# Three bottleneck blocks, two with deformable convolution, then a non-local block

A Trainium2 kernel in raw Bass, and a series of changes to it. Each change is traced through the code, then its result is given.

The kernel runs hand-placed programs on the sync, GpSimd, vector, scalar and tensor queues, ordered against one another only by semaphores. In each deformable block (`b` 0 and 1) the scalar engine writes the features to `feat`, the tensor engine transposes them into PSUM, and the scalar and vector engines copy them to `feat_t`. The sync queue stores `feat_t` as a DRAM table whose row for a pixel holds that pixel and the one an image row below it. Seven of the nine taps are gathered from that table by GpSimd into the ring `G` and weighted by the vector engine with `corner_w`; the last two, the dense taps, are built from `feat` by matmuls with interpolation matrices `S`. Counts such as `s_pad`, `s_tr`, `s_tab`, `s_gather` and `s_gw` order each producer against its consumer and guard the PSUM banks that are used again.

## The inputs

The reference program's inputs, by name, type and shape:

~~~text
x: float32 [1, 256, 32, 32]
L0_conv_mask: float32 [1, 4, 8, 8]
L0_conv_w1: float32 [64, 64, 1, 1]
L0_conv_w2: float32 [64, 16, 3, 3]
L0_conv_w3: float32 [256, 16, 1, 1]
L1_conv_w1: float32 [64, 256, 1, 1]
L1_conv_gn1_scale: float32 [64]
L1_conv_gn1_bias: float32 [64]
L1_conv_w_off: float32 [27, 64, 3, 3]
L1_conv_b_off: float32 [27]
L1_conv_w2: float32 [64, 64, 3, 3]
L1_conv_gn2_scale: float32 [64]
L1_conv_gn2_bias: float32 [64]
L1_conv_w3: float32 [256, 64, 1, 1]
L1_conv_gn3_scale: float32 [256]
L1_conv_gn3_bias: float32 [256]
L2_conv_w1: float32 [64, 256, 1, 1]
L2_conv_b1: float32 [64]
L2_conv_w_off: float32 [18, 64, 3, 3]
L2_conv_b_off: float32 [18]
L2_conv_w2: float32 [64, 64, 3, 3]
L2_conv_b2: float32 [64]
L2_conv_w3: float32 [256, 64, 1, 1]
L2_conv_b3: float32 [256]
L3_conv_theta_w: float32 [16, 256]
L3_conv_theta_b: float32 [16]
L3_conv_phi_w: float32 [16, 256]
L3_conv_phi_b: float32 [16]
L3_conv_g_w: float32 [16, 256]
L3_conv_g_b: float32 [16]
L3_conv_w_w: float32 [256, 16]
L3_conv_w_b: float32 [256]
L3_conv_bn_gamma: float32 [256]
L3_conv_bn_beta: float32 [256]
~~~

## The kernel

This version passes the check below. Parts that the changes do not touch are left out, as marked.

~~~python
from contextlib import ExitStack
import concourse.bass as bass
from concourse import mybir
F32 = mybir.dt.float32
F32R = mybir.dt.float32r
I32 = mybir.dt.int32
ALU = mybir.AluOpType
ACT = mybir.ActivationFunctionType
P = 128
C = 256
CT = C // P
H = W = 32
N = H * W
HALF = N // 2
TILES = N // P
ROWS = P // W
HID = 64
TAPS = 9
DENSE = 2
GTAPS = TAPS - DENSE
PAIRS = GTAPS // 2
CHUNKS = DENSE * TILES
PARTS = [(0, 4), (4, GTAPS)]
UNITS = len(PARTS) * TILES
IDLE = [13, 6, 14, 8, 12, 8, 10, 2, 6, 2, 4, 2, 3, 3, 1, 1]
LAG = 2
BESIDE = [0, 0, 1, 1, 2, 1, 1, 2, 1, 1, 2, 1, 1, 2, 0, 0]
RESIDUAL = [1, 0, 1, 2]
AHEAD = 2
FIRST_TAP_ENDS = [sum(BESIDE[:u + 1]) >= TILES for u in range(UNITS)].index(True)
PREPARE = [(-1, -1, -1), (3, FIRST_TAP_ENDS - AHEAD, 5)]
HRING = 3
SRING = 4
CORNERS = 4
PATCH = CORNERS * HID
PW = W + 2
GROUPS0 = 4
G0 = HID // GROUPS0
D = 16
EPS = 1e-5
MAGIC = 1.5 * 2.0 ** 23
SLOT = 32
RING = 5
FIRST = [("w1c", CT * G0), ("w1m", CT * GROUPS0), ("mask", 64), ("w2c", TAPS * G0),
         ("w2m", GROUPS0), ("w3c", HID), ("w3m", GROUPS0), ("ident", P)]
SECOND = [("g2", P), ("g8", P), ("base", 3 * TILES * TAPS), ("dbase", 3 * CHUNKS), ("sel", 3 * DENSE), ("ramp", W + P),
          ("b1w1", CT * HID), ("b1off", TAPS * 27), ("b1boff", 27), ("b1w2", (PAIRS + 1) * HID), ("b1wd", DENSE * HID), ("b1w3", C),
          ("gn1s", 1), ("gn1b", 1), ("gn2s", 1), ("gn2b", 1), ("gn3s", CT), ("gn3b", CT),
          ("b2w1", CT * HID), ("b2off", TAPS * 18), ("b2boff", 18), ("b2w2", (PAIRS + 1) * HID), ("b2wd", DENSE * HID), ("b2w3", C),
          ("b2b1", 1), ("b2b2", 1), ("b2b3", CT),
          ("tpgw", CT * 4 * D), ("pgb", 2 * D), ("thb", 1), ("www", C),
          ("bns", CT), ("bnb", CT)]
B_C1 = 0
B_OM = 2
B_ST = [2, 3]
B_SMALL = 3
B_OFF = 4
B_V = 0
B_D = [4, 5]
B_Y = 6
B_C3 = 4
def width(fields):
    return sum(n for _, n in fields)
def conv_chain(nc, x_in, first_in, second_in, wb_in, out):
    with ExitStack() as ctx:
        def sb(name, shape, dt=F32):
            return ctx.enter_context(nc.sbuf_tensor(name, shape, dt))
        def sem(name):
            return ctx.enter_context(nc.semaphore(name))
# ... lines 70 to 77 left out
        for tile, fields in ((first, FIRST), (second, SECOND)):
            at = 0
            for name, n in fields:
                fld[name] = tile[:, at:at + n]
                at += n
        ident = fld["ident"]
        mask_x = sb("mask_x", [HID, 8, W])
        mask = sb("mask", [P, N])
        w1bd = sb("w1bd", [P, CT, GROUPS0, G0])
        w2s = sb("w2s", [P, TAPS, 2, HID], F32R)
        w3bd = sb("w3bd", [HID, GROUPS0, HID])
        feat = sb("feat", [HID, N + W])
        split = sb("split", [P, PW, PW], F32R)
        offw = [sb(f"offw{b}", [P, TAPS, 4, SLOT], F32R) for b in range(2)]
        om_sb = sb("om_sb", [2 * SLOT, N])
        om_split = sb("om_split", [P, N], F32R)
        m0 = sb("m0", [P, N])
        hid = 3 * [sb("hid", [HID, N])]
        feat_t = sb("feat_t", [P, TILES, 2, HID])
        bias_pos = [sb(f"bias_pos{b}", [P, 3, TILES, TAPS]) for b in range(2)]
        pos = sb("pos", [P, 3, TILES * TAPS])
        low = sb("low", [P, 2, TILES * TAPS])
        row_y = sb("row_y", [P, TILES * TAPS])
        dist = sb("dist", [P, 2, TILES * TAPS])
        absd = sb("absd", [P, 2, 2, TILES * TAPS])
        hat = sb("hat", [P, 2, 2, TILES * TAPS])
        sig = sb("sig", [P, TILES * TAPS])
        corner_w = sb("corner_w", [P, TILES * TAPS * CORNERS])
        hat_m = sb("hat_m", [P, 2, TILES * TAPS])
        idx = [sb(f"idx{b}", [P, TILES * TAPS], I32) for b in range(2)]
        G = sb("G", [P, RING, GTAPS, PATCH])
        GW = sb("GW", [P, CORNERS, GTAPS, HID])
        GA = sb("GA", [P, 2, GTAPS, HID])
        GS = sb("GS", [P, 2, GTAPS, HID])
# ... lines 112 to 114 left out
        V = sb("V", [P, TILES, DENSE, HID])
# ... lines 116 to 124 left out
        S = [S_own[:], x0[:, 0, :], x0[:, 1, :], mask[:]]
# ... lines 126 to 135 left out
        half_neg = sb("half_neg", [P, CT])
        pgT = feat[0:2 * D]
        pg = sb("pg", [P, TILES, 2 * D])
        th = sb("th", [2 * D, N])
        mt = sb("mt", [D, D])
        at_w = sb("at_w", [D + 1, C])
        ps = ctx.enter_context(nc.psum_tensor("ps", [P, 8, 512], F32))
        table = [nc.dram_tensor(f"table{b}", (N // 2, 2, P), F32, kind="Internal").ap()
# ... lines 144 to 152 left out
        s_c1 = [sem(f"s_c1_{b}") for b in range(3)]
        s_pad = [sem(f"s_pad{b}") for b in range(3)]
        s_hi = [sem(f"s_hi{b}") for b in range(3)]
        s_lo = [sem(f"s_lo{b}") for b in range(3)]
# ... lines 157 to 173 left out
        s_ftA, s_ftD = sem("s_ftA"), sem("s_ftD")
        s_tab = [sem(f"s_tab{b}") for b in range(2)]
        s_pos, s_idx, s_dist, s_abs = sem("s_pos"), sem("s_idx"), sem("s_dist"), sem("s_abs")
        s_hat, s_sig, s_w4 = sem("s_hat"), sem("s_sig"), sem("s_w4")
        s_gather = [[[sem(f"s_gather{b}_{t}_{part}") for part in range(len(PARTS))]
                     for t in range(TILES)] for b in range(2)]
        s_gw = sem("s_gw")
# ... lines 181 to 206 left out
        def half(ap, h):
            return ap[:, h * HALF:(h + 1) * HALF]
        def half_rows(h):
            return slice(1 + h * H // 2, 1 + (h + 1) * H // 2)
        def as_rows(ap):
            return ap.rearrange("p (y x) -> p y x", x=W)
        def quarter(m, h):
            return ps[:, B_C3 + 2 * m + h, :]
        def chunks_at(u):
            return range(sum(BESIDE[:u]), sum(BESIDE[:u + 1]))
        def prepared_at(u, b):
            return [(i, axis) for i in range(DENSE) for axis in range(3 - b)
                    if PREPARE[i][axis] == u]
        QUARTERS = [(h, m) for h in range(2) for m in range(CT)]
        LAST_QUARTERS = [(0, 1), (0, 0), (1, 0), (1, 1)]
        order = [(b, i, axis, h) for b in range(2) for i in range(DENSE)
                 for axis in range(0, 3 - b, 2) for h in range(2)]
        def turn(*which):
            return order.index(which) % len(B_D), order.index(which) // len(B_D)
        def table_rows(tab, part):
            rows = tab.rearrange("r s e -> (r s) e").rearrange("(t p) e -> p t e", p=P)
            return rows[:, part * TILES // 2:(part + 1) * TILES // 2, :]
        def table_source(part):
            return (feat_t[:, part * TILES // 2:(part + 1) * TILES // 2]
                    .rearrange("p t s e -> p t (s e)"))
        @block.sync
        def _(sp):
            sp.dma_start(first[:], first_in).then_inc(s_first, 16)
            sp.dma_start(x0[:, 1, :], x_in[1]).then_inc(s_x[1], 16)
            sp.dma_start(second[:], second_in).then_inc(s_second, 16)
            sp.dma_start(at_w[D:D + 1, :], wb_in).then_inc(s_wb, 16)
            for b in range(2):
                sp.wait_ge(s_ftA, b + 1)
                sp.dma_start(table_rows(table[b], 0), table_source(0)).then_inc(s_tab[b], 16)
                sp.wait_ge(s_ftD, b + 1)
                sp.dma_start(table_rows(table[b], 1), table_source(1)).then_inc(s_tab[b], 16)
            for h, m in QUARTERS:
                sp.wait_ge(s_yo[m], h + 1)
                sp.dma_start(half(out[m], h), half(yo[:, m, :], h)).then_inc(s_out, 16)
            sp.wait_ge(s_out, 16 * len(QUARTERS))
        @block.gpsimd
        def _(pool):
            pool.memset(zeros[:], 0.0).then_inc(s_zero, 1)
            pool.memset(split[:].bitcast(F32), 0.0).then_inc(s_const, 1)
            for b in range(2):
                pool.memset(offw[b][:].bitcast(F32), 0.0).then_inc(s_const, 1)
            pool.memset(feat[:, N:], 0.0).then_inc(s_const, 1)
            pool.memset(half_neg[:], -0.5).then_inc(s_const, 1)
            pool.memset(th[:], 1.0).then_inc(s_const, 1)
            def power(norm, p, m):
                pool.wait_ge(s_var, norm)
                pool.tensor_tensor(rstd[0:p, 0:m], var[0:p, 0:m], half_neg[0:p, 0:m],
                                   ALU.pow).then_inc(s_pow, 1)
            def gathers(b):
                pool.wait_ge(s_tab[b], 32)
                for t in range(TILES):
                    done = b * TILES + t
                    if t % (TILES // 2) == 0:
                        pool.wait_ge(s_idx, 2 * b + t // (TILES // 2) + 1)
                    if done >= RING:
                        pool.wait_ge(s_gw, len(PARTS) * (done - RING + 1))
                    for k in range(GTAPS):
                        n = t * TAPS + k
                        pool.indirect_dma_start(
                            out=G[:, done % RING, k, :], out_offset=None, in_=table[b],
                            in_offset=bass.IndirectOffsetOnAxis(ap=idx[b][:, n:n + 1], axis=1),
                        ).then_inc(s_gather[b][t][int(k >= PARTS[1][0])], 16)
            power(1, HID, 1)
            gathers(0)
            power(2, HID, 1)
            power(3, P, CT)
            gathers(1)
            power(4, P, CT)
        @block.vector
        def _(dve):
            steps = [0]
            bias_steps = [0]
            def then(ins):
                steps[0] += 1
                ins.then_inc(s_d, 1)
                dve.wait_ge(s_d, steps[0])
            def channel_stats(norm, p, m):
                for i in range(m):
                    then(dve.bn_aggr(mv[0:p, i, :], st[0:p, i, :, :].rearrange("p a b -> p (a b)")))
                for i in range(m):
                    ins = dve.scalar_tensor_tensor(out=mv[0:p, i, 1:2], in0=mv[0:p, i, 0:1],
                                                   scalar=mv[0:p, i, 0:1], in1=mv[0:p, i, 1:2],
                                                   op0=ALU.mult, op1=ALU.add)
                    ins.then_inc(s_mv, 1) if i == m - 1 else then(ins)
            def scale_bias(norm, p, m, mean, gamma, beta):
                then(dve.tensor_scalar(nb[0:p, 0:m], mean, -1.0, None, ALU.mult))
                dve.wait_ge(s_pow, norm)
                then(dve.tensor_tensor(sc[0:p, 0:m], rstd[0:p, 0:m], gamma, ALU.mult))
                for i in range(m):
                    dve.scalar_tensor_tensor(out=nb[0:p, i:i + 1], in0=nb[0:p, i:i + 1],
                                             scalar=sc[0:p, i:i + 1], in1=beta[:, i:i + 1],
                                             op0=ALU.mult, op1=ALU.add).then_inc(s_sb, 1)
                bias_steps[0] += m
                dve.wait_ge(s_sb, bias_steps[0])
            def group_norm(norm, p, m, gamma, beta):
                dve.wait_ge(s_gm, norm)
                then(dve.tensor_copy(gm[0:p, 0:m, :],
                                     ps[0:p, B_OM, 0:2 * m].rearrange("p (m s) -> p m s", s=2)))
                for i in range(m):
                    then(dve.scalar_tensor_tensor(out=var[0:p, i:i + 1], in0=gm[0:p, i, 0:1],
                                                  scalar=gm[0:p, i, 0:1], in1=gm[0:p, i, 1:2],
                                                  op0=ALU.mult, op1=ALU.subtract))
                dve.tensor_scalar(var[0:p, 0:m], var[0:p, 0:m], -1.0, EPS, ALU.mult,
                                  ALU.add).then_inc(s_var, 1)
                scale_bias(norm, p, m, gm[0:p, 0:m, 0], gamma, beta)
            dve.wait_ge(s_first, 16)
            w1c = fld["w1c"].rearrange("p (t o) -> p t o", t=CT)
            w1m = fld["w1m"].rearrange("p (t g) -> p t g", t=CT)
            dve.tensor_tensor(w1bd[:], w1c[:, :, None, :].to_broadcast([P, CT, GROUPS0, G0]),
                              w1m[:, :, :, None].to_broadcast([P, CT, GROUPS0, G0]),
                              ALU.mult).then_inc(s_wbd, 1)
            then(dve.tensor_copy(mask_x[:].rearrange("p y (x r) -> p (y x) r", r=4),
                                 fld["mask"][0:HID, :, None].to_broadcast([HID, 64, 4])))
            then(dve.tensor_copy(mask[0:HID].rearrange("p (y r x) -> p y r x", r=4, x=W),
                                 mask_x[:, :, None, :].to_broadcast([HID, 8, 4, W])))
# ... lines 327 to 332 left out
            dve.tensor_tensor(w2s[:, :, 1], w2, w2s[:, :, 0].bitcast(F32),
                              ALU.subtract).then_inc(s_wbd, 1)
            dve.tensor_tensor(w3bd[:], fld["w3c"][0:HID, None, :].to_broadcast([HID, GROUPS0, HID]),
                              fld["w3m"][0:HID, :, None].to_broadcast([HID, GROUPS0, HID]),
                              ALU.mult).then_inc(s_wbd, 1)
            dve.wait_ge(s_const, 6)
            for h in range(2):
                dve.wait_ge(s_c1[0], h + 1)
                then(dve.tensor_tensor(half(m0[0:HID], h), ps[0:HID, B_C1 + h, :],
                                       half(mask[0:HID], h), ALU.mult))
                dve.scalar_tensor_tensor(out=half(m0[0:HID], h), in0=half(m0[0:HID], h), scalar=0.0,
# ... lines 344 to 353 left out
            dve.tensor_copy(sel[:].rearrange("p d a q -> p (d a) q"),
                            fld["sel"][:, :, None].to_broadcast([P, 3 * DENSE, P])).then_inc(s_sel, 1)
            dve.tensor_copy(ramp[:], fld["ramp"][0:1, :]).then_inc(s_sel, 1)
            dbase = fld["dbase"].rearrange("p (a d t) -> p a d t", a=3, d=DENSE)
            def offset_operands(b):
                bo = fld[f"b{b + 1}boff"].rearrange("p (a k) -> p a k", k=TAPS)
                dve.tensor_tensor(dbias[b][:, 0:3 - b], dbase[:, 0:3 - b],
                                  bo[:, 0:3 - b, GTAPS:, None].to_broadcast([P, 3 - b, DENSE, TILES]),
                                  ALU.add).then_inc(s_dbias, 1)
                n = (3 - b) * TAPS
                for a in range(3 - b):
                    dve.tensor_tensor(bias_pos[b][:, a], base[:, a],
                                      bo[:, a, None, :].to_broadcast([P, TILES, TAPS]),
                                      ALU.add).then_inc(s_bpos, 1)
                w = fld[f"b{b + 1}off"].rearrange("p (t o) -> p t o", o=n)
# ... lines 369 to 379 left out
            for q, (h, m) in enumerate(QUARTERS):
                if m:
                    dve.wait_ge(s_c3[0], q + 1)
                    dve.tensor_scalar(half(x1[:, m, :], h), quarter(m, h), 0.0, None,
                                      ALU.max).then_inc(s_xd[0], 1)
            offset_operands(1)
            def split_image(b):
                for h in range(2):
                    rows = slice(1 + h * H // 2, 1 + (h + 1) * H // 2)
                    src = as_rows(half(feat, h))
                    dve.wait_ge(s_pad[b], h + 1)
                    hi = split[0:HID, rows, 1:1 + W]
                    dve.tensor_copy(hi, src).then_inc(s_hi[b], 1)
                    dve.wait_ge(s_hi[b], h + 1)
                    dve.tensor_tensor(split[HID:P, rows, 1:1 + W], src, hi.bitcast(F32),
                                      ALU.subtract).then_inc(s_lo[b], 1)
            def sampling(b):
                axes = 3 - b
                dve.wait_ge(s_tr, 2 * b + 2)
                dve.tensor_copy(feat_t[:, TILES // 2:].rearrange("p j s e -> p (j s e)"),
                                ps[:, B_C1 + 1, :]).then_inc(s_ftD, 1)
                if b:
                    dve.wait_ge(s_w4, 1)
                if not b:
                    dve.wait_ge(s_bpos, 5)
                for h in range(2):
                    om = (ps[:, B_OM + h, 0:TILES * SLOT]
                          .rearrange("p (t s o) -> p t s o", s=2, o=SLOT))
                    tiles = slice(h * TILES // 2, (h + 1) * TILES // 2)
                    n = slice(h * TILES // 2 * TAPS, (h + 1) * TILES // 2 * TAPS)
                    dve.wait_ge(s_om, 2 * b + h + 1)
                    out_pos = pos[:, 0:axes, n].rearrange("p a (t k) -> p t a k", k=TAPS)
                    for part, other in enumerate((bias_pos[b][:, 0:axes, tiles]
                                                  .rearrange("p a t k -> p t a k"), out_pos)):
                        dve.tensor_tensor(
                            out_pos,
                            om[:, :, part, 0:axes * TAPS].rearrange("p t (a k) -> p t a k", k=TAPS),
                            other, ALU.add).then_inc(s_pos, 1)
                        dve.wait_ge(s_pos, 4 * b + 2 * h + part + 1)
                    then(dve.tensor_scalar(low[:, :, n], pos[:, 0:2, n], -0.5, 0.0, ALU.add, ALU.max))
                    then(dve.tensor_scalar(low[:, :, n], low[:, :, n], MAGIC, MAGIC + W - 2,
                                           ALU.add, ALU.min))
                    then(dve.tensor_scalar(row_y[:, n], low[:, 1, n], MAGIC, float(W),
                                           ALU.subtract, ALU.mult))
                    dve.scalar_tensor_tensor(out=idx[b][:, n], in0=low[:, 0, n], scalar=MAGIC,
                                             in1=row_y[:, n], op0=ALU.subtract,
                                             op1=ALU.add).then_inc(s_idx, 1)
                for h in range(2):
                    dve.wait_ge(s_omhi, 2 * b + h + 1)
                    dve.tensor_tensor(half(om_split[2 * SLOT:], h), half(om_sb, h),
                                      half(om_split[0:2 * SLOT], h).bitcast(F32),
                                      ALU.subtract).then_inc(s_omlo, 1)
                dve.scalar_tensor_tensor(out=dist[:], in0=low[:], scalar=MAGIC, in1=pos[:, 0:2],
                                         op0=ALU.subtract, op1=ALU.subtract).then_inc(s_dist, 1)
                dve.wait_ge(s_hat, b + 1)
                hy = hat[:, :, 1, :]
                if b == 0:
                    dve.wait_ge(s_sig, 1)
                    then(dve.tensor_tensor(hat_m[:], hat[:, :, 1, :],
                                           sig[:, None, :].to_broadcast([P, 2, TILES * TAPS]), ALU.mult))
                    hy = hat_m[:]
                w4 = corner_w[:].rearrange("p (n x y) -> p n x y", x=2, y=2)
                hx = hat[:, :, 0, :]
                dve.tensor_tensor(
                    w4, hx.rearrange("p r n -> p n r")[:, :, :, None].to_broadcast([P, TILES * TAPS, 2, 2]),
                    hy.rearrange("p r n -> p n r")[:, :, None, :].to_broadcast([P, TILES * TAPS, 2, 2]),
                    ALU.mult).then_inc(s_w4, 1)
                dve.wait_ge(s_w4, b + 1)
            def modulate(i):
                dve.wait_ge(s_hx, i + 1)
                for h in range(2):
                    n, count = turn(0, i, 2, h)
                    dve.wait_ge(s_free[n], count + 1)
                dve.tensor_tensor(hat_x[:, i], hat_x[:, i], mod_x[:], ALU.mult).then_inc(s_hxm, 1)
                dve.wait_ge(s_hxm, i + 1)
            def hidden_stats(h):
                dve.wait_ge(s_c2[1], h + 1)
                then(dve.bn_stats(st[0:HID, 0, h, :], ps[0:HID, B_C1 + h, :]))
            def weigh(b):
                for h in range(2):
                    dve.wait_ge(s_V, 2 * b + h + 1)
                    dve.tensor_copy(half(V[:].rearrange("p t d e -> p (t d e)"), h),
                                    ps[:, B_V + h, :])
                def product(c):
                    cd = b * CHUNKS + c
                    if c % TILES == 0:
                        if b == 0:
                            modulate(c // TILES)
                        else:
                            dve.wait_ge(s_hx, DENSE + c // TILES + 1)
                    dve.wait_ge(s_hy, cd + 1)
                    if cd >= SRING:
                        dve.wait_ge(s_dense, cd - SRING + 1)
                    dve.tensor_tensor(S[cd % SRING], hat_y[cd % HRING], hat_x[:, c // TILES],
                                      ALU.mult).then_inc(s_S, 1)
                for u in range(UNITS):
                    if u == UNITS - 1 and not b:
                        hidden_stats(0)
                    chunks = list(chunks_at(u + 1))
                    t, part = divmod(u, len(PARTS))
                    k0, k1 = PARTS[part]
                    done = b * UNITS + u
                    w = corner_w[:, (t * TAPS + k0) * CORNERS:(t * TAPS + k1) * CORNERS]
                    dve.wait_ge(s_gather[b][t][part], 16 * (k1 - k0))
                    if done >= 2:
                        dve.wait_ge(s_gs, done - 1)
                    dve.tensor_tensor(
                        GW[:, :, k0:k1].rearrange("p c k e -> p k c e"),
                        G[:, (b * TILES + t) % RING, k0:k1].rearrange("p k (c e) -> p k c e", e=HID),
                        w.rearrange("p (k c) -> p k c", c=CORNERS)[:, :, :, None]
                        .to_broadcast([P, k1 - k0, CORNERS, HID]), ALU.mult).then_inc(s_gw, 1)
                    if chunks:
                        product(chunks.pop(0))
# ... lines 493 to 502 left out
            for h in range(2):
                dve.wait_ge(s_c1[1], h + 1)
                then(dve.bn_stats(st[0:HID, 0, h, :], ps[0:HID, B_C1 + h, :]))
            channel_stats(1, HID, 1)
            group_norm(1, HID, 1, fld["gn1s"][0:HID], fld["gn1b"][0:HID])
# ... lines 508 to 530 left out
            for h in range(2):
                dve.wait_ge(s_pgm, h + 1)
                tiles = slice(h * TILES // 2, (h + 1) * TILES // 2)
                dve.tensor_tensor(pg[:, tiles], ps[:, B_OM + h, 0:TILES * D]
                                  .rearrange("p (t e) -> p t e", e=2 * D),
                                  fld["pgb"][:, None, :].to_broadcast([P, TILES // 2, 2 * D]),
                                  ALU.add).then_inc(s_pg, 1)
            dve.wait_ge(s_mtm, 1)
            dve.tensor_scalar(mt[:], ps[0:D, B_SMALL, 0:D], 1.0 / N, None, ALU.mult).then_inc(s_mt, 1)
            dve.wait_ge(s_atm, 1)
            dve.tensor_copy(at_w[0:D, :], ps[0:D, B_SMALL, 0:C]).then_inc(s_at, 1)
# ... lines 542 to 544 left out
            for m in range(CT):
                then(dve.bn_aggr(mv[:, m, :], st[:, m, :, :].rearrange("p a b -> p (a b)")))
            dve.tensor_scalar(var[:], mv[:, :, 1], EPS, None, ALU.add).then_inc(s_var, 1)
            scale_bias(4, P, CT, mv[:, :, 0], fld["bns"], fld["bnb"])
            for h in range(2):
# ... lines 550 to 556 left out
        def _(act):
# ... lines 558 to 564 left out
                               ACT.Copy).then_inc(s_hi[0], 1)
            for h in range(2):
                act.wait_ge(s_c2[0], h + 1)
                act.activation(half(m0[0:HID], h), ps[HID:P, B_OM + h, :], ACT.Copy).then_inc(s_low, 1)
            for q, (h, m) in enumerate(QUARTERS):
                if not m:
                    act.wait_ge(s_c3[0], q + 1)
                    act.activation(half(x1[:, m, :], h), quarter(m, h), ACT.Relu).then_inc(s_xa[0], 1)
            def features(b, scale, bias):
                for h in range(2):
                    act.wait_ge(s_c1[b], h + 1)
                    act.activation(half(feat, h), ps[0:HID, B_C1 + h, :], ACT.Relu,
                                   scale=scale, bias=bias).then_inc(s_pad[b], 1)
            def sampling(b):
                act.wait_ge(s_tr, 2 * b + 1)
                act.activation(feat_t[:, 0:TILES // 2].rearrange("p j s e -> p (j s e)"), ps[:, B_C1, :],
                               ACT.Copy).then_inc(s_ftA, 1)
                for h in range(2):
                    act.wait_ge(s_omc, 2 * b + h + 1)
                    act.activation(half(om_sb, h), ps[0:2 * SLOT, B_OFF + h, :],
                                   ACT.Copy).then_inc(s_omA, 1)
                for h in range(2):
                    act.wait_ge(s_omA, 2 * b + h + 1)
                    act.activation(half(om_split[0:2 * SLOT], h), half(om_sb, h),
                                   ACT.Copy).then_inc(s_omhi, 1)
                if b == 0:
                    act.wait_ge(s_pos, 4)
                    act.activation(sig[:], pos[:, 2], ACT.Sigmoid).then_inc(s_sig, 1)
                act.wait_ge(s_dist, b + 1)
                for r in range(2):
                    act.activation(absd[:, r], dist[:], ACT.Abs, bias=float(r)).then_inc(s_abs, 1)
                act.wait_ge(s_abs, 2 * b + 2)
                act.activation(hat[:], absd[:], ACT.Relu, scale=-1.0, bias=1.0).then_inc(s_hat, 1)
# ... lines 598 to 612 left out
            def prepare_modulation(b, i):
                if i:
                    act.wait_ge(s_hxm, i)
                for h in range(2):
                    n, count = turn(b, i, 2, h)
                    act.wait_ge(s_full[n], count + 1)
                    act.activation(half(mod_x, h), ps[:, B_D[n], :], ACT.Sigmoid,
                                   bias=dbias[b][:, 2, i, 0:1]).then_inc(s_free[n], 1)
            def prepare(b, u):
                for i, axis in prepared_at(u, b):
                    if axis == 0:
                        prepare_x(b, i)
                    if axis == 2:
                        prepare_modulation(b, i)
# ... lines 627 to 639 left out
            def hidden(h):
                act.wait_ge(s_c2[2], h + 1)
                act.activation(half(hid[2], h), ps[0:HID, B_C1 + h, :], ACT.Relu,
                               bias=fld["b2b2"][0:HID]).then_inc(s_hid[2], 1)
            def result(h):
                act.wait_ge(s_c3[2], LAST_QUARTERS.index((h, 0)) + 1)
                act.activation(half(x3[:, 0, :], h), quarter(0, h), ACT.Relu,
                               bias=fld["b2b3"][:, 0:1]).then_inc(s_xa[2], 1)
            def phi_g(h):
                act.wait_ge(s_tpg, h + 1)
                act.activation(half(pgT, h), ps[2 * D:4 * D, B_C1 + h, :], ACT.Copy).then_inc(s_pgT, 1)
            def samples(b):
                act.wait_ge(s_dbias, 2)
                prepare(b, -1)
                for u in range(UNITS):
                    for c in chunks_at(u + AHEAD):
                        chunk(b, c)
                    if u == UNITS - 1 and b:
                        hidden(0)
                    t, part = divmod(u, len(PARTS))
                    act.wait_ge(s_st, b * UNITS + u + 1)
                    act.activation(sT[:, t % 2, 2 * part:2 * part + 2], ps[:, B_ST[part], 0:2 * P]
                                   .rearrange("p (q n) -> p q n", n=P), ACT.Copy).then_inc(s_sT, 1)
                    prepare(b, u)
# ... lines 664 to 668 left out
            for h in range(2):
                act.activation(half(hid[1], h), ps[0:HID, B_C1 + h, :], ACT.Relu,
                               scale=sc[0:HID, 0:1], bias=nb[0:HID, 0:1]).then_inc(s_hid[1], 1)
            for q, (h, m) in enumerate(QUARTERS):
# ... lines 673 to 683 left out
            for h in range(2):
                act.activation(half(th[0:D], h), ps[0:D, B_C1 + h, :], ACT.Identity,
                               bias=fld["thb"][0:D]).then_inc(s_th, 1)
            act.wait_ge(s_sb, 1 + 1 + CT + CT)
# ... lines 688 to 694 left out
        def _(pe):
            def keep_clock(bank, n, operand=ident):
                for _ in range(n):
                    pe.matmul(ps[:, bank, 0:P], operand, operand, start=True, stop=True)
            def conv1(b, weights, src, ready):
                m = weights.shape[2]
                for h in range(2):
                    for t in range(CT):
                        pe.wait_ge(ready[t], h + 1)
                        mm = pe.matmul(ps[0:m, B_C1 + h, :], weights[:, t, :], half(src[:, t, :], h),
                                       start=(t == 0), stop=(t == CT - 1))
                    mm.then_inc(s_c1[b], 1)
            def residual(src, quarters):
                for h, m in quarters:
                    pe.matmul(quarter(m, h), ident, half(src[:, m, :], h), start=True, stop=False)
            def conv3(b, weights, start):
                for h in range(2):
                    pe.wait_ge(s_hid[b], h + 1)
                    for m in range(CT):
                        pe.matmul(quarter(m, h), weights[:, m * P:(m + 1) * P], half(hid[b], h),
                                  start=start, stop=True).then_inc(s_c3[b], 1)
            def group_stats(norm, p, m, matrix):
                pe.wait_ge(s_mv, norm)
                pe.matmul(ps[0:p, B_OM, 0:2 * m], matrix[0:p, 0:p],
                          mv[0:p, 0:m, :].rearrange("p m s -> p (m s)"),
                          start=True, stop=True).then_inc(s_gm, 1)
            def features(b):
                for t in range(TILES):
                    for side in range(2):
                        if t == 0 and side == 0:
                            pe.wait_ge(s_pad[b + 1], 1)
                        if t == TILES // 2 - 1 and side == 1:
                            pe.wait_ge(s_pad[b + 1], 2)
                        at = t % (TILES // 2) * P + side * HID
                        first_col = t * P + side * W
                        tr = pe.transpose(ps[:, B_C1 + t // (TILES // 2), at:at + HID],
                                          feat[:, first_col:first_col + P], ident[0:HID, 0:HID])
                    if t % (TILES // 2) == TILES // 2 - 1:
                        tr.then_inc(s_tr, 1)
                keep_clock(7, IDLE[10 + b])
                pe.wait_ge(s_offw, b + 1)
                def to_pixels(h):
                    pe.wait_ge(s_omA, 2 * b + h + 1)
                    for t in range(TILES // 2):
                        om = pe.transpose(ps[:, B_OM + h, t * 2 * SLOT:(t + 1) * 2 * SLOT],
                                          half(om_sb, h)[:, t * P:(t + 1) * P],
                                          ident[0:2 * SLOT, 0:2 * SLOT])
                    om.then_inc(s_om, 1)
                for h in range(2):
                    for k in range(TAPS):
                        if h == 0 and k % 6 == 0:
                            pe.wait_ge(s_lo[b + 1], k // 6 + 1)
                        r = h * H // 2 + k // 3
                        om = pe.matmul(ps[:, B_OFF + h, :],
                                       offw[b][:, k].rearrange("p s o -> p (s o)"),
                                       split[:, r:r + H // 2, k % 3:k % 3 + W],
                                       start=(k == 0), stop=(k == TAPS - 1))
                        if h and k == 3:
                            to_pixels(0)
                    om.then_inc(s_omc, 1)
                to_pixels(1)
            def last_conv3(h, m):
                pe.wait_ge(s_hid[2], h + 1)
                pe.matmul(quarter(m, h), fld["b2w3"][0:HID, m * P:(m + 1) * P], half(hid[2], h),
                          start=False, stop=True).then_inc(s_c3[2], 1)
            def deform(b, weights, dense_weights):
                w = weights.rearrange("p (q o) -> p q o", o=HID)
                for h in range(2):
                    pe.wait_ge(s_ftD if h else s_ftA, b + 1)
                    for t in range(4):
                        mm = pe.matmul(ps[:, B_V + h, t * P:(t + 1) * P],
                                       feat[:, (4 * h + t) * P:(4 * h + t + 1) * P],
                                       dense_weights[0:HID, :], start=True, stop=True)
                    mm.then_inc(s_V, 1)
                def positions(u):
                    for i, axis in prepared_at(u, b):
                        for h in range(2):
# ... lines 772 to 782 left out
                            if axis < 2:
                                own = (ramp[:, None, 0:W] if axis == 0
                                       else ramp[:, h * H // 2:(h + 1) * H // 2, None])
                                mm = pe.matmul(dst, ramp[:, W:],
                                               own.to_broadcast([1, H // 2, W]),
                                               start=False, stop=True)
                            mm.then_inc(full, 1)
                def dense(c):
                    pe.wait_ge(s_S, b * CHUNKS + c + 1)
                    for h in range(2):
                        mm = pe.matmul(ps[0:HID, B_C1 + h, :], V[:, c % TILES, c // TILES, :],
                                       half(S[(b * CHUNKS + c) % SRING], h), start=(c == 0),
                                       stop=(c == CHUNKS - 1 and h == 0))
                        if c == CHUNKS - 1 and h == 0:
                            mm.then_inc(s_c2[b + 1], 1)
                    mm.then_inc(s_dense, 1)
                def pairs(u):
                    return range(u % 2 * 2, u % 2 * 2 + 2)
                def contract(u):
                    t = u // len(PARTS)
                    pe.wait_ge(s_sT, b * UNITS + u + 1)
                    for q in pairs(u):
                        mm = pe.matmul(ps[0:HID, B_C1 + t // 4, t % 4 * P:(t % 4 + 1) * P], w[:, q, :],
                                       sT[:, t % 2, q], start=False, stop=(u == UNITS - 1 and q == PAIRS))
                    if u == UNITS - 1:
                        mm.then_inc(s_c2[b + 1], 1)
# ... lines 809 to 812 left out
                def residual_at(u):
                    i = u - (UNITS - len(RESIDUAL))
                    return QUARTERS[sum(RESIDUAL[:i]):sum(RESIDUAL[:i + 1])] if i >= 0 else []
# ... lines 816 to 843 left out
            def theta_phi_g(h):
                first = [m for half_of, m in LAST_QUARTERS if half_of == h]
                for i in first:
                    pe.wait_ge(s_xd[2] if i else s_xa[2], h + 1)
                    mm = pe.matmul(ps[0:4 * D, B_C1 + h, :], tpgw[:, i, :], half(x3[:, i, :], h),
                                   start=(i == first[0]), stop=(i == first[-1]))
                mm.then_inc(s_tpg, 1)
            def phi_g_to_pixels(h):
                pe.wait_ge(s_pgT, h + 1)
                for t in range(TILES // 2):
                    tr = pe.transpose(ps[:, B_OM + h, t * 2 * D:(t + 1) * 2 * D],
                                      half(pgT, h)[:, t * P:(t + 1) * P], ident[0:2 * D, 0:2 * D])
                tr.then_inc(s_pgm, 1)
            pe.wait_ge(s_zero, 1)
            keep_clock(7, IDLE[0], zeros[:])
# ... lines 859 to 948 left out
def pack(fields, parts):
    import numpy as np
    packed = np.zeros((P, width(fields)), np.float32)
    at = 0
    for name, n in fields:
        a = parts[name]
        a = a.reshape(a.shape[0], -1)
        packed[:a.shape[0], at:at + a.shape[1]] = a
        at += n
    return packed
def lay_out(i):
    import numpy as np
    def col(v):
        return v.reshape(-1, P).T
    def twice(v):
        return np.concatenate([v, v]).reshape(P, 1)
    def taps(w):
        return np.tile(w.reshape(w.shape[0], HID, TAPS).transpose(1, 2, 0), (2, 1, 1))
    def channels(w):
        return w.reshape(w.shape[0], CT, P).transpose(2, 1, 0)
    def dense(w):
        return w.reshape(HID, HID, TAPS)[:, :, GTAPS:].transpose(1, 2, 0)
    def pairs(w):
        w = w.reshape(HID, HID, TAPS).transpose(2, 1, 0)[:GTAPS]
        w = np.concatenate([w[:-1], np.zeros_like(w[:1]), w[-1:]], 0)
        return w.reshape(PAIRS + 1, P, HID).transpose(1, 0, 2)
    def rows(v):
        return np.broadcast_to(v.reshape(1, -1), (P, v.size))
    xy = [2 * k + 1 for k in range(TAPS)] + [2 * k for k in range(TAPS)]
# ... lines 978 to 983 left out
    parts.update({
        "w1c": w1, "mask": np.tile(np.repeat(m, G0, 0), (2, 1)), "w2c": w2, "w3c": w3,
# ... lines 986 to 1004 left out
def kernel(**inputs):
# ... lines 1006 to 1011 left out
    args = [nc.dram_tensor(k, a.shape, mybir.dt.from_np(a.dtype), kind="ExternalInput").ap()
            for k, a in arrays.items()]
    out = nc.dram_tensor("out", (CT, P, N), F32, kind="ExternalOutput").ap()
# ... lines 1015 to 1018 left out
~~~

## The check

Each version is built for the chip and then run in the instruction-level simulator with its race detector on. The run must end, and the outputs must be finite and agree with the reference within bounds. A version can fail by a data race (a PSUM bank conflict among them), a semaphore race, a deadlock, NaN or inf, wrong values, a read of memory that it has not written, or a refusal by the build. The simulator fills memory that was never written with NaN and refuses most reads of bytes that still belong to an earlier tile.

## Change 1, to the kernel above

~~~diff
--- before.py
+++ after.py
@@ -40,6 +40,7 @@
 EPS = 1e-5
 MAGIC = 1.5 * 2.0 ** 23
 SLOT = 32
+RUN = N // P
 RING = 5
 FIRST = [("w1c", CT * G0), ("w1m", CT * GROUPS0), ("mask", 64), ("w2c", TAPS * G0),
          ("w2m", GROUPS0), ("w3c", HID), ("w3m", GROUPS0), ("ident", P)]
@@ -93,7 +94,7 @@
         om_split = sb("om_split", [P, N], F32R)
         m0 = sb("m0", [P, N])
         hid = 3 * [sb("hid", [HID, N])]
-        feat_t = sb("feat_t", [P, TILES, 2, HID])
+        feat_t = sb("feat_t", [P, RUN, 2, HID])
         bias_pos = [sb(f"bias_pos{b}", [P, 3, TILES, TAPS]) for b in range(2)]
         pos = sb("pos", [P, 3, TILES * TAPS])
         low = sb("low", [P, 2, TILES * TAPS])
@@ -224,11 +225,11 @@
         def turn(*which):
             return order.index(which) % len(B_D), order.index(which) // len(B_D)
         def table_rows(tab, part):
-            rows = tab.rearrange("r s e -> (r s) e").rearrange("(t p) e -> p t e", p=P)
-            return rows[:, part * TILES // 2:(part + 1) * TILES // 2, :]
+            rows = tab.rearrange("r s e -> (r s) e").rearrange("(p j) e -> p j e", j=RUN)
+            return rows[:, part * RUN // 2:(part + 1) * RUN // 2, :]
         def table_source(part):
-            return (feat_t[:, part * TILES // 2:(part + 1) * TILES // 2]
-                    .rearrange("p t s e -> p t (s e)"))
+            return (feat_t[:, part * RUN // 2:(part + 1) * RUN // 2]
+                    .rearrange("p j s e -> p j (s e)"))
         @block.sync
         def _(sp):
             sp.dma_start(first[:], first_in).then_inc(s_first, 16)
@@ -396,7 +397,7 @@
             def sampling(b):
                 axes = 3 - b
                 dve.wait_ge(s_tr, 2 * b + 2)
-                dve.tensor_copy(feat_t[:, TILES // 2:].rearrange("p j s e -> p (j s e)"),
+                dve.tensor_copy(feat_t[:, RUN // 2:].rearrange("p j s e -> p (j s e)"),
                                 ps[:, B_C1 + 1, :]).then_inc(s_ftD, 1)
                 if b:
                     dve.wait_ge(s_w4, 1)
@@ -719,17 +720,15 @@
                           mv[0:p, 0:m, :].rearrange("p m s -> p (m s)"),
                           start=True, stop=True).then_inc(s_gm, 1)
             def features(b):
-                for t in range(TILES):
+                pe.wait_ge(s_pad[b + 1], 2)
+                for j in range(RUN):
                     for side in range(2):
-                        if t == 0 and side == 0:
-                            pe.wait_ge(s_pad[b + 1], 1)
-                        if t == TILES // 2 - 1 and side == 1:
-                            pe.wait_ge(s_pad[b + 1], 2)
-                        at = t % (TILES // 2) * P + side * HID
-                        first_col = t * P + side * W
-                        tr = pe.transpose(ps[:, B_C1 + t // (TILES // 2), at:at + HID],
-                                          feat[:, first_col:first_col + P], ident[0:HID, 0:HID])
-                    if t % (TILES // 2) == TILES // 2 - 1:
+                        at = (2 * j + side) % RUN * HID
+                        first_col = j + side * W
+                        tr = pe.transpose(ps[:, B_C1 + j // (RUN // 2), at:at + HID],
+                                          feat[:, first_col:first_col + (P - 1) * RUN + 1:RUN],
+                                          ident[0:HID, 0:HID])
+                    if j % (RUN // 2) == RUN // 2 - 1:
                         tr.then_inc(s_tr, 1)
                 keep_clock(7, IDLE[10 + b])
                 pe.wait_ge(s_offw, b + 1)
~~~

The change regroups the sampling table so each partition of `feat_t` carries `RUN` consecutive pixels, with strided transposes in the tensor engine's `features`, matching DRAM views, and one `s_pad` wait of 2. Two things are to be checked: whether each `feat_t` entry reaches the `table` row of its own pixel, and whether every column the strided slice of `feat` reads is in bounds and written beforehand.

`RUN = N // P` is 8, so `feat[:, first_col:first_col + (P - 1) * RUN + 1:RUN]` puts column `8 * p + j + side * W` on partition p: pixel `8 * p + j`, or the one an image row below. It lands in bank `B_C1 + j // 4` at `(2 * j + side) % 8 * 64`. The scalar copy moves the first bank to entries 0 to 3 and the vector copy the second to entries 4 to 7, 512 floats each. `"(p j) e -> p j e"` sends entry j of partition p to row `8 * p + j`, its own pixel.

The largest column read is 7 + 32 + 1016 = 1055, the last of `N + W` = 1056. Every slice crosses both halves of `feat`, and `pe.wait_ge(s_pad[b + 1], 2)` precedes all transposes. The scalar engine's `features` raises that count after each half and waits for no transpose in between, so 2 is reached, with both source banks already read. The zeroed tail from column 1024 is read behind a count of 2, as the kernel above reads it at `t` 7, `side` 1.

Verdict: it passes the check.

Result: the version passed the check.

## Change 2, on top of change 1

This one passes the check and is taken as given; a later change starts from it.

~~~diff
--- before.py
+++ after.py
@@ -578,7 +578,7 @@
                                    scale=scale, bias=bias).then_inc(s_pad[b], 1)
             def sampling(b):
                 act.wait_ge(s_tr, 2 * b + 1)
-                act.activation(feat_t[:, 0:TILES // 2].rearrange("p j s e -> p (j s e)"), ps[:, B_C1, :],
+                act.activation(feat_t[:, 0:RUN // 2].rearrange("p j s e -> p (j s e)"), ps[:, B_C1, :],
                                ACT.Copy).then_inc(s_ftA, 1)
                 for h in range(2):
                     act.wait_ge(s_omc, 2 * b + h + 1)
~~~

## Change 3, to the kernel above

~~~diff
--- before.py
+++ after.py
@@ -40,6 +40,7 @@
 EPS = 1e-5
 MAGIC = 1.5 * 2.0 ** 23
 SLOT = 32
+RUN = N // P
 RING = 5
 FIRST = [("w1c", CT * G0), ("w1m", CT * GROUPS0), ("mask", 64), ("w2c", TAPS * G0),
          ("w2m", GROUPS0), ("w3c", HID), ("w3m", GROUPS0), ("ident", P)]
@@ -93,7 +94,7 @@
         om_split = sb("om_split", [P, N], F32R)
         m0 = sb("m0", [P, N])
         hid = 3 * [sb("hid", [HID, N])]
-        feat_t = sb("feat_t", [P, TILES, 2, HID])
+        feat_t = sb("feat_t", [P, RUN, 2, HID])
         bias_pos = [sb(f"bias_pos{b}", [P, 3, TILES, TAPS]) for b in range(2)]
         pos = sb("pos", [P, 3, TILES * TAPS])
         low = sb("low", [P, 2, TILES * TAPS])
@@ -224,11 +225,11 @@
         def turn(*which):
             return order.index(which) % len(B_D), order.index(which) // len(B_D)
         def table_rows(tab, part):
-            rows = tab.rearrange("r s e -> (r s) e").rearrange("(t p) e -> p t e", p=P)
-            return rows[:, part * TILES // 2:(part + 1) * TILES // 2, :]
+            rows = tab.rearrange("r s e -> (r s) e").rearrange("(p j) e -> p j e", j=RUN)
+            return rows[:, part * RUN // 2:(part + 1) * RUN // 2, :]
         def table_source(part):
-            return (feat_t[:, part * TILES // 2:(part + 1) * TILES // 2]
-                    .rearrange("p t s e -> p t (s e)"))
+            return (feat_t[:, part * RUN // 2:(part + 1) * RUN // 2]
+                    .rearrange("p j s e -> p j (s e)"))
         @block.sync
         def _(sp):
             sp.dma_start(first[:], first_in).then_inc(s_first, 16)
@@ -396,7 +397,7 @@
             def sampling(b):
                 axes = 3 - b
                 dve.wait_ge(s_tr, 2 * b + 2)
-                dve.tensor_copy(feat_t[:, TILES // 2:].rearrange("p j s e -> p (j s e)"),
+                dve.tensor_copy(feat_t[:, RUN // 2:].rearrange("p j s e -> p (j s e)"),
                                 ps[:, B_C1 + 1, :]).then_inc(s_ftD, 1)
                 if b:
                     dve.wait_ge(s_w4, 1)
@@ -577,7 +578,7 @@
                                    scale=scale, bias=bias).then_inc(s_pad[b], 1)
             def sampling(b):
                 act.wait_ge(s_tr, 2 * b + 1)
-                act.activation(feat_t[:, 0:TILES // 2].rearrange("p j s e -> p (j s e)"), ps[:, B_C1, :],
+                act.activation(feat_t[:, 0:RUN // 2].rearrange("p j s e -> p (j s e)"), ps[:, B_C1, :],
                                ACT.Copy).then_inc(s_ftA, 1)
                 for h in range(2):
                     act.wait_ge(s_omc, 2 * b + h + 1)
~~~

The change introduces `RUN`, uses it in the `feat_t` shape and slices, and views the table rows as `(p j)` instead of `(t p)`, leaving the tensor engine's `features` as printed. Two things are to be checked: whether the pixel that `features` transposes into each `feat_t` entry is the pixel of the row `table_rows` assigns it, and whether both `feat_t` copies match their PSUM banks in size.

In the tensor engine's `features`, `first_col = t * P + side * W` and the slice is 128 consecutive columns, so the transpose puts pixel `128 * t + p` on partition p. Both copies keep that order, and `feat_t[p, t]` holds pixel `128 * t + p`. The new view `"(p j) e -> p j e"` with `j=RUN` sends entry j of partition p to row `8 * p + j`. Pixel 1, on partition 1 in entry 0, is stored in row 8, while row 1 receives entry 1 of partition 0, which is pixel 128. The rows are a permutation of the pixels.

The sizes do agree: `RUN` is 8, each half is 4 * 2 * 64 = 512 floats, and a bank holds 512. Every table row is written, so the gathers read finite data.

The index in `idx` is still `W` times the row plus the column, so the gather fetches the row of the wanted pixel and, in every row but 0 and 1023, finds another pixel's features there. The seven gathered taps of both deformable blocks are wrong, and the output leaves its bound.

Verdict: it gives wrong values.

Result: the version gave wrong values.

~~~text
output 0 (1, 256, 32, 32): relative error 7.031e-01 (under 2e-2 is asked for); farthest at (0, 153, 8, 5): 0.504119873046875 for 9.33890151977539
~~~

## Change 4, on top of change 2

~~~diff
--- before.py
+++ after.py
@@ -439,11 +439,11 @@
                     then(dve.tensor_tensor(hat_m[:], hat[:, :, 1, :],
                                            sig[:, None, :].to_broadcast([P, 2, TILES * TAPS]), ALU.mult))
                     hy = hat_m[:]
-                w4 = corner_w[:].rearrange("p (n x y) -> p n x y", x=2, y=2)
+                w4 = corner_w[:].rearrange("p (n y x) -> p n y x", x=2, y=2)
                 hx = hat[:, :, 0, :]
                 dve.tensor_tensor(
-                    w4, hx.rearrange("p r n -> p n r")[:, :, :, None].to_broadcast([P, TILES * TAPS, 2, 2]),
-                    hy.rearrange("p r n -> p n r")[:, :, None, :].to_broadcast([P, TILES * TAPS, 2, 2]),
+                    w4, hx.rearrange("p r n -> p n r")[:, :, None, :].to_broadcast([P, TILES * TAPS, 2, 2]),
+                    hy.rearrange("p r n -> p n r")[:, :, :, None].to_broadcast([P, TILES * TAPS, 2, 2]),
                     ALU.mult).then_inc(s_w4, 1)
                 dve.wait_ge(s_w4, b + 1)
             def modulate(i):
~~~

The change lays out the four corner weights in `corner_w` with y as the outer index and x as the inner, and swaps the broadcast axes of `hx` and `hy` to suit. Two things are to be checked: whether the corner order in `corner_w` is the order of the corners in each gathered patch of `G`, and whether `hx` and `hy` each vary along their own axis of `w4`.

A table row holds 128 floats: `side` 0 is the pixel itself and `side` 1 is the pixel `W` columns further in `feat`, one image row below. Each gather fills `PATCH` = 256 floats of `G`, so it takes rows n and n + 1. The four groups of 64 are therefore (x0, y0), (x0, y1), (x1, y0), (x1, y1), with x outer. The multiply into `GW` pairs group c of `"p k (c e) -> p k c e"` with weight c of `"p (k c) -> p k c"`. With `"p (n y x) -> p n y x"` weight 1 is (x1, y0) and weight 2 is (x0, y1). The two middle corners get each other's weight.

The broadcasts are consistent among themselves: `hx` varies along the last axis, x, and `hy` along the one before it, y, so `w4[n, y, x]` is the right product for its label.

For fractions 0.25 in x and 0.75 in y, corner (x0, y1) needs 0.75 * 0.75 = 0.5625 and receives 0.25 * 0.25 = 0.0625. The gathered taps interpolate wrongly wherever the two exchanged weights differ, with finite values, and the output misses the reference.

Verdict: it gives wrong values.

Result: the version gave wrong values.

~~~text
output 0 (1, 256, 32, 32): relative error 5.829e-01 (under 2e-2 is asked for); farthest at (0, 72, 5, 30): -0.41496700048446655 for 7.322820663452148
~~~
